# A change to a kernel

A Trainium2 kernel in raw Bass. Each change is traced through the code before it is run; then its result is given, and at the end why.

## The inputs

The reference program's inputs, by name, type and shape:

~~~text
x: float32 [4, 512, 256]
cond_2048: float32 [4, 512]
L0_cond_ln_g: float32 [256]
L0_cond_ln_b: float32 [256]
L0_cond_ada_w: float32 [768, 512]
L0_cond_ada_b: float32 [768]
L0_cond_in_proj_w: float32 [1024, 256]
L0_cond_conv_w: float32 [512, 4]
L0_cond_conv_b: float32 [512]
L0_cond_x_proj_w: float32 [96, 512]
L0_cond_dt_proj_w: float32 [512, 64]
L0_cond_dt_proj_b: float32 [512]
L0_cond_A_log: float32 [512, 16]
L0_cond_D_param: float32 [512]
L0_cond_out_proj_w: float32 [256, 512]
~~~

## The kernel

This version passes the check below. Lines that stand in the diff are not repeated here, as marked.

~~~python
import concourse.bass as bass
from concourse import mybir
from contextlib import ExitStack
def mamba_block(nc, x_rows, x_cols, c_cols, vectors, ada_w, in_x_w, in_z_w, x_proj_w, dt_proj_w, out_w, out_cols):
    F32 = mybir.dt.float32
    ALU = mybir.AluOpType
    ACT = mybir.ActivationFunctionType
    P = 128
    BATCHES, T, D = x_rows.shape
    DC = D // P
    KT = T // P
    DI = in_x_w.shape[2]
    C = DI // P
    E_DBL = x_proj_w.shape[2]
    R = dt_proj_w.shape[0] - 1
    N = (E_DBL - R) // 2
    TAPS = 4
    CC = c_cols.shape[1]
    EA = ada_w.shape[2] // P
    EPS = 1e-5
    U = N * C
    at = {}
    col = 0
    for name, width in (("ln_g", DC), ("ln_b", DC), ("ada_b", EA), ("conv_w", C * TAPS), ("conv_b", C),
                        ("d_param", C), ("a_log", C * N)):
        at[name] = col
        col += width
    VCOLS = col
    LAG = 5
# ... lines 30 to 35 stand in the diff
            return ctx.enter_context(nc.sbuf_tensor(name, shape, dt))
        def sem(name):
            return ctx.enter_context(nc.semaphore(name))
        vec = sb("vec", [P, VCOLS])
        w_x = sb("w_x", [P, DC, DI])
        w_z = sb("w_z", [P, DC, DI])
        w_xp = sb("w_xp", [P, C, E_DBL])
        w_dt = sb("w_dt", [R + 1, DI])
        w_out = sb("w_out", [P, C, D])
        ident = sb("ident", [P, P])
        v_buf = sb("v_buf", [P, RV, KT, DI])
        w_ada = v_buf[:].rearrange("p a k d -> p (a k d)")[:, 0:CC * EA * P].rearrange("p (c e) -> p c e", c=CC)
        cond = sb("cond", [P, CC, BATCHES])
        cond_s = sb("cond_s", [P, CC, BATCHES])
# ... lines 50 to 55 stand in the diff
        xt_sb = sb("xt_sb", [P, DC, T])
        stats = sb("stats", [P, KT, 6])
        mean_var = sb("mean_var", [P, KT, 2])
        var_eps = sb("var_eps", [P, KT])
        minus_half = sb("minus_half", [P, KT])
        rstd = sb("rstd", [P, KT])
        xh = sb("xh", [P, KT, D])
        xn = sb("xn", [P, 2, DC, T])
        u = sb("u", [P, C, T])
        dt_rank = sb("dt_rank", [R + 1, T])
        bc = sb("bc", [P, T])
        soft = sb("soft", [P, 2, T])
        dt = sb("dt", [P, 2, C, T])
        dtu = sb("dtu", [P, C, T])
        du = u
        dtu_rows = sb("dtu_rows", [P, 2, KT, DI])
        bc_rows = sb("bc_rows", [P, 2, KT, 2 * N])
        z_rows = sb("z_rows", [P, KT, DI])
        c_rep = sb("c_rep", [P, RC, T])
        d_a = sb("d_a", [P, RA, T])
        h = sb("h", [P, RH, T])
        prod = sb("prod", [P, RP, T])
        yg = sb("yg", [P, KT, DI])
        yg_cols = sb("yg_cols", [P, C, T])
        o_sb = sb("o_sb", [P, DC, T])
# ... lines 81 to 89 stand in the diff
        loaded_w_dt = sem("loaded_w_dt")
        loaded_w_out = sem("loaded_w_out")
        loaded_vec = sem("loaded_vec")
        loaded_x = [sem(f"loaded_x{i}") for i in range(2)]
        loaded_xt = sem("loaded_xt")
# ... lines 95 to 113 stand in the diff
        tap_ready = sem("tap_ready")
        conv_step = sem("conv_step")
        u_ready = sem("u_ready")
        sp_step = sem("sp_step")
        sp_ready = sem("sp_ready")
        dtu_ready = sem("dtu_ready")
        du_ready = sem("du_ready")
        v_act = sem("v_act")
# ... lines 122 to 127 stand in the diff
        gated = sem("gated")
        order = []
        def put(pos, engine, *what):
            order.append((pos, len(order), engine, what))
# ... lines 132 to 217 stand in the diff
            sp.dma_start(x_sb[:, 1], x_rows[1].rearrange("(k p) d -> p k d", p=P)).then_inc(loaded_x[1], 16)
            sp.dma_start(w_z[:], in_z_w).then_inc(loaded_w_z, 16)
            sp.dma_start(w_out[:], out_w).then_inc(loaded_w_out, 16)
            sp.dma_start(xt_sb[:], x_cols[0].rearrange("(i p) t -> p i t", p=P)).then_inc(loaded_xt, 16)
            for what in work_of("sp"):
                if what[0] == "xp":
                    b = what[2]
                    sp.wait_ge(taken["xp"], b + 1)
                    sp.dma_start(c_dram[b], bc[R + N:R + 2 * N, :]).then_inc(c_stored, 16)
                    if b + 2 < BATCHES:
                        sp.wait_ge(xh_ready, b + 1)
                        sp.dma_start(x_sb[:, b % 2], x_rows[b + 2].rearrange("(k p) d -> p k d", p=P)).then_inc(loaded_x[b % 2], 16)
                elif what[0] == "load_c":
                    b, n = what[1:]
                    s = b * N + n
                    sp.wait_ge(c_stored, 16 * (b + 1))
                    if s >= RC:
# ... lines 235 to 244 stand in the diff
        @block.gpsimd
        def _(pool):
            nc.gpsimd.memset(ident[:], 0.0).then_inc(ident_zero, 1)
            pool.wait_ge(ident_zero, 1)
            nc.gpsimd.affine_select(out=ident[:], in_=ident[:], compare_op=ALU.not_equal, fill=1.0, base=0,
                                    pattern=[[-1, P]], channel_multiplier=1).then_inc(ident_ready, 1)
            nc.gpsimd.memset(minus_half[:], -0.5).then_inc(ident_ready, 1)
            pool.wait_ge(ident_ready, 2)
            nc.gpsimd.memset(dt_rank[R:R + 1, :], 1.0).then_inc(ident_ready, 1)
            pool.wait_ge(ident_ready, 3)
            for what in work_of("pool"):
                if what[0] == "unit":
                    b, n, c = what[1:]
                    i = unit_no(b, n, c)
                    s = b * N + n
                    if c == 0:
                        pool.wait_ge(c_loaded[s % RC], 16 * (s // RC + 1))
                    pool.wait_ge(scan_done, i + 1)
                    if i >= RP:
                        pool.wait_ge(sum_done, i - RP + 1)
                    nc.gpsimd.tensor_tensor(prod[:, i % RP, :], h[:, i % RH, :], c_rep[:, s % RC, :], ALU.mult).then_inc(prod_ready, 1)
                elif what[0] == "rstd":
# ... lines 267 to 273 stand in the diff
                        pool.wait_ge(made["du"], nth("du", KT - 1, b - 1))
                    nc.gpsimd.tensor_tensor(dtu[:, c, :], dt[:, b % 2, c, :], u[:, c, :], ALU.mult).then_inc(dtu_ready, 1)
# ... lines 276 to 294 stand in the diff
                        last = nc.tensor.transpose(ps[:, k * P:(k + 1) * P], xh[:, k, j * P:(j + 1) * P], ident[:])
                elif kind == "in":
                    if first:
                        pe.wait_ge(loaded_w_x, 16)
                        pe.wait_ge(taken["xt"], nth("xt", DC - 1, b))
                    last = nc.tensor.matmul(ps[:], lhsT=w_x[:, step, j * P:(j + 1) * P], rhs=xn[:, b % 2, step, :],
                                            start=first, stop=final)
                elif kind == "z":
                    if first:
                        pe.wait_ge(loaded_w_z, 16)
                    last = nc.tensor.matmul(ps[:], lhsT=xn[:, b % 2, step, j * P:(j + 1) * P], rhs=w_z[:, step, :],
                                            start=first, stop=final)
# ... lines 307 to 335 stand in the diff
                    last.then_inc(made[kind], 1)
# ... lines 337 to 372 stand in the diff
            src, dst = dtu_rows[:, b % 2, k, :], v_buf[:, (b * N + n) % RV, k, :]
            if eng is nc.scalar:
                op = nc.scalar.activation(dst, src, ACT.Copy, scale=scale)
            else:
# ... lines 377 to 403 stand in the diff
                        act.wait_ge(mod_ready, 1)
                    if b > 1:
                        act.wait_ge(made["z"], nth("z", KT - 1, b - 2))
                    nc.scalar.activation(xn[:, b % 2, j, :], ps[:], ACT.Identity, scale=ln_scale[:, j, b:b + 1],
# ... lines 408 to 427 stand in the diff
                    if i >= 2:
                        act.wait_ge(dt_ready, i - 1)
                    nc.scalar.activation(soft[:, i % 2, :], ps[:], ACT.Abs).then_inc(sp_step, 1)
                    act.wait_ge(sp_step, 2 * i + 1)
                    nc.scalar.activation(soft[:, i % 2, :], soft[:, i % 2, :], ACT.Exp, scale=-1.0).then_inc(sp_step, 1)
                    act.wait_ge(sp_step, 2 * i + 2)
# ... lines 434 to 501 stand in the diff
                    last.then_inc(ln_step, 1)
                    dve.wait_ge(ln_step, 3 * b + 1)
                    for k in range(KT):
                        last = nc.vector.bn_aggr(mean_var[:, k, :], stats[:, k, :])
                    last.then_inc(ln_step, 1)
                    dve.wait_ge(ln_step, 3 * b + 2)
                    nc.vector.tensor_scalar(var_eps[:], mean_var[:, :, 1], EPS, None, ALU.add).then_inc(ln_step, 1)
                elif kind == "xh":
                    dve.wait_ge(rstd_ready, b + 1)
                    if b > 0:
                        dve.wait_ge(made["xt"], nth("xt", DC - 1, b - 1))
                    for k in range(KT):
                        last = nc.vector.tensor_scalar(xh[:, k, :], x_sb[:, b % 2, k, :], mean_var[:, k, 0:1],
# ... lines 515 to 521 stand in the diff
                        dve.wait_ge(conv_step, (TAPS - 2) * (b * C + j) + delay - 1)
                    w = at["conv_w"] + j * TAPS + TAPS - 1 - delay
                    nc.vector.scalar_tensor_tensor(u[:, j, delay:T], ps[:, 0:T - delay], vec[:, w:w + 1], u[:, j, delay:T],
# ... lines 525 to 578 stand in the diff
    import concourse.bacc as bacc
    from concourse import mybir
    from concourse.bass_utils import run_bass_kernel_spmd
    w = {k.removeprefix("L0_cond_"): np.asarray(v) for k, v in inputs.items()}
    P = 128
    def chunks(a):
        return np.ascontiguousarray(np.moveaxis(a.reshape(a.shape[0] // P, P, *a.shape[1:]), 0, 1))
    x = w["x"]
    DI = w["in_proj_w"].shape[0] // 2
    names = ["ln_g", "ln_b", "ada_b", "conv_w", "conv_b", "D_param", "A_log"]
    laid = {
        "x_rows": x,
        "x_cols": x.transpose(0, 2, 1),
        "c_cols": chunks(w["cond_2048"].T),
        "vectors": np.concatenate([chunks(w[n]).reshape(P, -1) for n in names], axis=1),
        "ada_w": chunks(w["ada_w"].T),
        "in_x_w": chunks(w["in_proj_w"][:DI].T),
        "in_z_w": chunks(w["in_proj_w"][DI:].T),
        "x_proj_w": chunks(w["x_proj_w"].T),
        "dt_proj_w": np.concatenate([w["dt_proj_w"].T, w["dt_proj_b"][None, :]], axis=0),
        "out_w": chunks(w["out_proj_w"].T),
    }
    nc = bacc.Bacc("TRN2", target_bir_lowering=False, num_devices=1)
    arrays, args = {}, []
    for name in _INS:
        a = np.ascontiguousarray(laid[name])
        arrays[f"in_{name}"] = a
        args.append(nc.dram_tensor(f"in_{name}", a.shape, mybir.dt.from_np(a.dtype), kind="ExternalInput").ap())
    B, T, D = x.shape
    args.append(nc.dram_tensor("out_cols", (B, D, T), mybir.dt.float32, kind="ExternalOutput").ap())
    mamba_block(nc, *args)
    r = run_bass_kernel_spmd(nc, [arrays], core_ids=[0])
    return np.ascontiguousarray(r.results[0]["out_cols"].transpose(0, 2, 1))
~~~

## The check

Each version is built for the chip and then run in the instruction-level simulator with its race detector on. The run must end, and the outputs must be finite and agree with the reference within bounds. A version can fail by a data race, a semaphore race, a deadlock, NaN or inf, wrong values, a read of memory that it has not written, or a refusal by the build. The simulator fills memory that was never written with NaN and refuses most reads of bytes that still belong to an earlier tile.

## Change 1, to the kernel above

~~~diff
--- before.py
+++ after.py
@@ -30,6 +30,7 @@
     RA, RH, RP = 4, 4, LAG + 2
     RV, RC = 3, 5
     DVE_V = (7, 9, 12, 14)
+    S = BATCHES * N
     ctx = ExitStack()
     with ctx:
         def sb(name, shape, dt=F32):
@@ -50,6 +51,7 @@
         ada = sb("ada", [P, EA, BATCHES])
         ln_scale = sb("ln_scale", [P, DC, BATCHES])
         ln_shift = sb("ln_shift", [P, DC, BATCHES])
+        pick_b = sb("pick_b", [P, P])
         a_exp = sb("a_exp", [P, C * N])
         a_neg = sb("a_neg", [P, C * N])
         x_sb = sb("x_sb", [P, 2, KT, D])
@@ -81,9 +83,9 @@
         c_dram = nc.dram_tensor("c_dram", [BATCHES, N, T], F32, kind="Internal").ap()
         y_ps = [ctx.enter_context(nc.psum_tensor(f"y_ps{k}", [P, DI], F32)) for k in range(KT)]
         dbu_ps = [ctx.enter_context(nc.psum_tensor(f"dbu_ps{i}", [P, T], F32)) for i in range(2)]
-        work_ps = [ctx.enter_context(nc.psum_tensor(f"work_ps{i}", [P, T], F32)) for i in range(2)]
+        work_ps = [ctx.enter_context(nc.psum_tensor(f"work_ps{i}", [P, T], F32)) for i in range(2)] + y_ps + dbu_ps
         loaded_c = sem("loaded_c")
-        loaded_ada_w = sem("loaded_ada_w")
+        loaded_ada_w = [sem(f"loaded_ada_w{i}") for i in range(2)]
         loaded_w_x = sem("loaded_w_x")
         loaded_w_z = sem("loaded_w_z")
         loaded_w_xp = sem("loaded_w_xp")
@@ -95,19 +97,22 @@
         c_stored = sem("c_stored")
         c_loaded = [sem(f"c_loaded{i}") for i in range(RC)]
         out_stored = sem("out_stored")
+        pick_ready = sem("pick_ready")
         ident_zero = sem("ident_zero")
         ident_ready = sem("ident_ready")
         cond_ready = sem("cond_ready")
         ada_mm = sem("ada_mm")
         mod_step = sem("mod_step")
         mod_ready = sem("mod_ready")
+        ada_read = sem("ada_read")
         a_exp_ready = sem("a_exp_ready")
         a_ready = sem("a_ready")
-        KINDS = {"xt": DC, "in": C, "z": KT, "xp": 1, "dt": C, "bct": 1, "du": KT, "yt": C, "o": DC}
+        KINDS = {"xt": DC, "in": C, "z": KT, "xp": 1, "dt": C, "bct": 1, "b_rep": 1, "du": KT, "yt": C, "o": DC}
         STEPS = {"in": DC, "z": DC, "xp": C, "o": C}
         made = {k: sem(f"{k}_made") for k in KINDS}
         taken = {k: sem(f"{k}_taken") for k in KINDS}
         dt_ready = taken["dt"]
+        rank_ready = sem("rank_ready")
         ln_step = sem("ln_step")
         rstd_ready = sem("rstd_ready")
         xh_ready = sem("xh_ready")
@@ -122,6 +127,7 @@
         v_dve = sem("v_dve")
         da_ready = sem("da_ready")
         dbu_ready = sem("dbu_ready")
+        dbu_first = sem("dbu_first")
         scan_done = sem("scan_done")
         prod_ready = sem("prod_ready")
         sum_done = sem("sum_done")
@@ -132,86 +138,142 @@
         bank_of = {}
         AA = 2
         def put_stage(pos, bank, kind, j, b, behind=(("act", AA),)):
-            bank_of[kind, j, b] = bank
+            bank_of[kind, j, b] = work_ps[bank]
             for step in range(STEPS.get(kind, 1)):
                 put(pos - (STEPS.get(kind, 1) - 1 - step) * 0.9, "pe", kind, j, b, step)
             for engine, lag in behind:
                 put(pos + lag, engine, kind, j, b)
+        def first_prologue():
+            put(-99, "dve", "stats", 0, 0)
+            put(-98, "pool", "rstd", 0, 0)
+            put(-97, "dve", "xh", 0, 0)
+            put(-96, "pe", "ada", 0, 2 * DC)
+            put(-96, "dve", "mod")
+            for i in range(DC):
+                put_stage(-95 + 0.1 * i, i, "xt", i, 0, (("act", 0),))
+            put(-94, "pe", "ada", 2 * DC, EA)
+            put(-83, "dve", "ada_gate")
+            for c in range(C):
+                on_pe = -90 + 2 * c
+                put_stage(on_pe, 2 + c, "in", c, 0, (("act", 1),))
+                for delay in range(1, TAPS):
+                    put(on_pe + 1, "dve", "tap", c, 0, delay)
+                put(on_pe + 3.5, "act", "silu_u", c, 0)
+            for k in range(2):
+                put_stage(-83 + k, k, "z", k, 0, (("act", 2.6),))
+            put(-79, "act", "exp_table", 0, 0)
+            put(-78.9, "act", "a_exp")
+            put(-78.1, "dve", "a_neg")
+            put_stage(-79, 7, "xp", 0, 0, (("dve", 0), ("sp", 0)))
+            put_stage(-77.4, 0, "bct", 0, 0, (("act", 2.9),))
+            put_stage(-77.3, 1, "b_rep", 0, 0, ())
+            for c in range(C):
+                on_pe = -78 + (c if c else 0)
+                put_stage(on_pe, 2 + c, "dt", c, 0, (("act", 0.4), ("dve", 1)))
+                put(on_pe + 1, "dve", "dtu", c, 0)
+                put(on_pe + 1, "dve", "first_dbu", c)
+            for k in range(KT):
+                put_stage(-73 + 0.1 * k, (0, 6, 7, 1)[k], "du", k, 0, (("act", 0),))
+            for c in range(C):
+                put(c + 0.5, "dve", "du", c, 0)
         def prologue(at, b):
-            put(at - 8, "dve", "stats", 0, b)
-            put(at - 7.5, "pool", "rstd", 0, b)
-            put(at - 2, "dve", "xh", 0, b)
+            late = 6 if b == 1 else 0
+            put(at - 8 + 1.5 * late, "dve", "stats", 0, b)
+            put(at - 7.5 + 1.5 * late, "pool", "rstd", 0, b)
+            put(at - 2 + late, "dve", "xh", 0, b)
             for i in range(DC):
-                put_stage(at + i, i % 2, "xt", i, b)
+                put_stage(at + i + late, i % 2, "xt", i, b)
             for c in range(C):
-                put_stage(at + 4 + 3.5 * c, c % 2, "in", c, b)
+                on_pe = at + (8 + 3.2 * c if late else 4 + 3.5 * c)
+                put_stage(on_pe, c % 2, "in", c, b)
                 for delay in range(1, TAPS):
-                    put(at + 4 + 3.5 * c + AA + 0.5, "dve", "tap", c, b, delay)
+                    put(on_pe + AA + 0.5, "dve", "tap", c, b, delay)
             put(at + 22.4, "act", "silu_table", 0, b)
-            put(at + 22.6, "act", "silu_u", 0, b)
+            for c in range(C):
+                put(at + 22.6, "act", "silu_u", c, b)
             put(at + 22.8, "act", "exp_table", 0, b)
             put_stage(at + 25.7, 0, "xp", 0, b, (("act", AA), ("sp", 5)))
             put_stage(at + 29, 1, "bct", 0, b)
             for c in range(C):
                 on_pe = at + 29.5 + 3 * c
-                put_stage(on_pe, c % 2, "dt", c, b, (("act", AA), ("dve", AA + 1), ("pool", AA + 2)))
+                put_stage(on_pe, c % 2, "dt", c, b, (("act", AA), ("dve", AA + 1)))
+                put(on_pe + AA + 2, "pool", "dtu", c, b)
                 put(at + 54 + c, "dve", "du", c, b)
             for k in range(KT):
                 put_stage(at + (49, 52, 52.8, 55.8)[k], k % 2, "du", k, b)
         def z_stage(at, b):
-            for k in range(KT):
+            for k in range(KT) if b else range(2, KT):
                 put_stage(at + (18, 20.5, 22, 22.3)[k], k % 2, "z", k, b, ())
                 put(at + (22.5 if k < 2 else 22.7), "act", "z", k, b)
             if b + 1 == BATCHES:
                 put(at + 22.4, "act", "silu_table", 0, b)
                 put(at + 22.8, "act", "exp_table", 0, b)
         def epilogue(at, b):
+            early = 37.5 if b + 2 == BATCHES else 0
             for c in range(C):
-                put_stage(at + (41.5, 44.5, 45, 48)[c], c % 2, "yt", c, b)
+                put_stage(at + (41.5, 44.5, 45, 48)[c] - early, c % 2, "yt", c, b)
             for i in range(DC):
-                put_stage(at + 60 + 3.4 * i, i % 2, "o", i, b, (("dve", 1), ("sp", 2)))
-        prologue(-U, 0)
-        put(-1, "act", "v", 0, 0)
+                put_stage(at + 58.7 + 3.3 * i - 1.19 * early, i % 2, "o", i, b, (("dve", 1), ("sp", 2)))
+        units = [(s // N, s % N, c) for s in range(S - 2) for c in range(C)]
+        units += [(s // N, s % N, c) for c in range(C) for s in (S - 2, S - 1)]
+        place = {unit: i for i, unit in enumerate(units)}
+        first_prologue()
         for b in range(BATCHES):
             if b + 1 < BATCHES:
                 prologue(b * U, b + 1)
             z_stage(b * U, b)
             if b > 0:
                 epilogue(b * U, b - 1)
-            for n in range(N):
-                s = b * N + n
-                put(-1 if s < RC else (s - RC + 1) * C + 0.5, "sp", "load_c", b, n)
-                for c in range(C):
-                    i = s * C + c
-                    for engine in ("act", "pe", "dve", "pool"):
-                        put(i, engine, "unit", b, n, c)
-                    if n == 0 and c == 0:
-                        put(i + LAG, "pe", "start", b)
-                    put(i + LAG, "pe", "sum", b, n, c)
-            put((b + 1) * U - 1 + LAG, "dve", "gate", b)
-        epilogue(BATCHES * U, BATCHES - 1)
+        for s in range(S):
+            put(-1 if s < RC else (s - RC + 1) * C + 0.5, "sp", "load_c", s // N, s % N)
+        for i, (b, n, c) in enumerate(units):
+            lag = LAG if i < len(units) - 2 * C else 3
+            for engine in ("act", "pe", "dve", "pool"):
+                put(i, engine, "unit", b, n, c)
+            if n == 0:
+                put(i + LAG, "pe", "start", b, c)
+            put(i + lag, "pe", "sum", b, n, c)
+            if n == N - 1:
+                put(i + lag + 0.1, "dve", "gate", b, c)
+                if b == BATCHES - 1:
+                    put_stage(i + lag + 0.5, 2 + c, "yt", c, b, (("act", 0),))
+                    for k in range(DC):
+                        bank_of["o", k, b] = work_ps[k]
+                        put(i + lag + 1, "pe", "o", k, b, c)
+        for i in range(DC):
+            put(S * C + 9, "dve", "o", i, BATCHES - 1)
+            put(S * C + 9, "sp", "o", i, BATCHES - 1)
+        for s in range(1, S):
+            b, n = s // N, s % N
+            for k in range(KT):
+                put((s - (2 if s == S - 1 else 1)) * C + k + 0.01 if s > 1 else -72.9 + 0.1 * k, "dve" if n in DVE_V or s == 1 else "act", "v", b, n, k)
         order.sort(key=lambda o: o[:2])
         def work_of(engine):
             return [what for _, _, e, what in order if e == engine]
         before = {}
-        last = {0: None, 1: None}
+        last = [None] * len(work_ps)
         for what in work_of("pe"):
             if what[0] in KINDS and what[3] == 0:
                 key = what[:3]
-                before[key], last[bank_of[key]] = last[bank_of[key]], key
+                bank = work_ps.index(bank_of[key])
+                before[key], last[bank] = last[bank], key
         def nth(kind, j, b):
             return b * KINDS[kind] + j + 1
         def unit_no(b, n, c):
-            return (b * N + n) * C + c
-        def v_count(b, n, on_dve):
-            per = len(DVE_V) if on_dve else N - len(DVE_V)
-            return b * per + sum((m in DVE_V) == on_dve for m in range(n + 1))
+            return place[b, n, c]
+        def v_engine(s):
+            return "dve" if s % N in DVE_V or s == 1 else "act"
+        v_ready = {"act": v_act, "dve": v_dve}
+        def v_count(s, engine):
+            return sum(v_engine(i) == engine for i in range(1, s + 1))
+        def dbu_count(i):
+            return i + 1 - C
         block = ctx.enter_context(nc.Block())
         @block.sync
         def _(sp):
-            sp.dma_start(x_sb[:, 0], x_rows[0].rearrange("(k p) d -> p k d", p=P)).then_inc(loaded_x[0], 16)
             sp.dma_start(cond[:], c_cols).then_inc(loaded_c, 16)
             sp.dma_start(vec[:], vectors).then_inc(loaded_vec, 16)
+            sp.dma_start(x_sb[:, 0], x_rows[0].rearrange("(k p) d -> p k d", p=P)).then_inc(loaded_x[0], 16)
             sp.dma_start(w_x[:], in_x_w).then_inc(loaded_w_x, 16)
             sp.dma_start(w_xp[:], x_proj_w).then_inc(loaded_w_xp, 16)
             sp.dma_start(w_dt[:], dt_proj_w).then_inc(loaded_w_dt, 16)
@@ -235,10 +297,10 @@
                         sp.wait_ge(prod_ready, (s - RC + 1) * C)
                     sp.dma_start(c_rep[:, s % RC, :], c_dram[b, n:n + 1, :].broadcast_to([P, T])).then_inc(c_loaded[s % RC], 16)
                 elif what[0] == "o":
-                    i, b = what[1:]
-                    sp.wait_ge(taken["o"], nth("o", i, b))
-                    sp.dma_start(out_cols[b, i * P:(i + 1) * P, :], o_sb[:, i, :]).then_inc(out_stored, 16)
-                    if i == DC - 1 and b + 1 < BATCHES:
+                    k, b = what[1:]
+                    sp.wait_ge(taken["o"], nth("o", k, b))
+                    sp.dma_start(out_cols[b, k * P:(k + 1) * P, :], o_sb[:, k, :]).then_inc(out_stored, 16)
+                    if k == DC - 1 and b + 1 < BATCHES:
                         sp.dma_start(xt_sb[:], x_cols[b + 1].rearrange("(i p) t -> p i t", p=P)).then_inc(loaded_xt, 16)
             sp.wait_ge(c_stored, 16 * BATCHES)
             sp.wait_ge(out_stored, 16 * DC * BATCHES)
@@ -267,7 +329,7 @@
                     b = what[2]
                     pool.wait_ge(ln_step, 3 * b + 3)
                     nc.gpsimd.tensor_tensor(rstd[:], var_eps[:], minus_half[:], ALU.pow).then_inc(rstd_ready, 1)
-                elif what[0] == "dt":
+                elif what[0] == "dtu":
                     c, b = what[1:]
                     pool.wait_ge(dt_ready, nth("dt", c, b))
                     if b > 0:
@@ -276,19 +338,21 @@
         @block.tensor
         def _(pe):
             pe.wait_ge(ident_ready, 3)
-            pe.wait_ge(loaded_ada_w, 16)
-            pe.wait_ge(cond_ready, 1)
-            for m in range(EA):
-                for k in range(CC):
-                    last = nc.tensor.matmul(dbu_ps[0][:, m * BATCHES:(m + 1) * BATCHES], lhsT=w_ada[:, k, m * P:(m + 1) * P],
-                                            rhs=cond_s[:, k, :], start=(k == 0), stop=(k == CC - 1))
-            last.then_inc(ada_mm, 1)
+            def ada_products(first, last):
+                for m in range(first, last):
+                    for k in range(CC):
+                        op = nc.tensor.matmul(dbu_ps[1 if m < 2 * DC else 0][:, m * BATCHES:(m + 1) * BATCHES], lhsT=w_ada[:, k, m * P:(m + 1) * P],
+                                              rhs=cond_s[:, k, :], start=(k == 0), stop=(k == CC - 1))
+                op.then_inc(ada_mm, 1)
             def stage(kind, j, b, step):
-                ps = work_ps[bank_of[kind, j, b]]
+                ps = bank_of[kind, j, b]
                 was = before[kind, j, b]
                 first, final = step == 0, step == STEPS.get(kind, 1) - 1
                 if first and was is not None:
-                    pe.wait_ge(taken[was[0]], nth(*was))
+                    if was[0] == "b_rep":
+                        pe.wait_ge(dbu_first, C)
+                    else:
+                        pe.wait_ge(taken[was[0]], nth(*was))
                 if kind == "xt":
                     pe.wait_ge(xh_ready, b + 1)
                     for k in range(KT):
@@ -307,29 +371,34 @@
                 elif kind == "xp":
                     if first:
                         pe.wait_ge(loaded_w_xp, 16)
-                        pe.wait_ge(u_ready, b + 1)
+                    pe.wait_ge(u_ready, nth("in", step, b))
                     last = nc.tensor.matmul(ps[0:E_DBL, :], lhsT=w_xp[:, step, :], rhs=u[:, step, :], start=first, stop=final)
                 elif kind == "dt":
                     pe.wait_ge(loaded_w_dt, 16)
-                    pe.wait_ge(taken["xp"], nth("xp", 0, b))
+                    pe.wait_ge(rank_ready, b + 1)
                     last = nc.tensor.matmul(ps[:], lhsT=w_dt[:, j * P:(j + 1) * P], rhs=dt_rank[:], start=True, stop=True)
                 elif kind == "bct":
                     pe.wait_ge(taken["xp"], nth("xp", 0, b))
                     for k in range(KT):
                         last = nc.tensor.transpose(ps[:, k * 2 * N:(k + 1) * 2 * N], bc[R:E_DBL, k * P:(k + 1) * P],
                                                    ident[R:E_DBL, R:E_DBL])
+                elif kind == "b_rep":
+                    pe.wait_ge(pick_ready, 1)
+                    last = nc.tensor.matmul(ps[:], lhsT=pick_b[R:E_DBL, :], rhs=bc[R:E_DBL, :], start=True, stop=True)
                 elif kind == "du":
+                    if b == 0 and ps is dbu_ps[0]:
+                        pe.wait_ge(ada_read, 1)
                     pe.wait_ge(dtu_ready, nth("dt", C - 1, b))
                     for c in range(C):
                         last = nc.tensor.transpose(ps[:, c * P:(c + 1) * P], dtu[:, c, j * P:(j + 1) * P], ident[:])
                 elif kind == "yt":
-                    pe.wait_ge(gated, KT * (b + 1))
+                    pe.wait_ge(gated, nth("yt", j, b))
                     for k in range(KT):
                         last = nc.tensor.transpose(ps[:, k * P:(k + 1) * P], yg[:, k, j * P:(j + 1) * P], ident[:])
                 elif kind == "o":
                     if first:
                         pe.wait_ge(loaded_w_out, 16)
-                        pe.wait_ge(taken["yt"], nth("yt", C - 1, b))
+                    pe.wait_ge(taken["yt"], nth("yt", step, b))
                     last = nc.tensor.matmul(ps[:], lhsT=w_out[:, step, j * P:(j + 1) * P], rhs=yg_cols[:, step, :],
                                             start=first, stop=final)
                 if final:
@@ -337,36 +406,41 @@
             for what in work_of("pe"):
                 if what[0] in KINDS:
                     stage(*what)
+                elif what[0] == "ada":
+                    pe.wait_ge(loaded_ada_w[0 if what[1] == 0 else 1], 16)
+                    pe.wait_ge(cond_ready, 1)
+                    ada_products(*what[1:])
                 elif what[0] == "unit":
                     b, n, c = what[1:]
                     i = unit_no(b, n, c)
+                    if i < C:
+                        continue
                     if c == 0:
-                        on_dve = n in DVE_V
-                        pe.wait_ge(v_dve if on_dve else v_act, v_count(b, n, on_dve))
-                    if i == 0:
-                        pe.wait_ge(mod_step, 1)
-                    if i >= 2:
+                        s = b * N + n
+                        pe.wait_ge(v_ready[v_engine(s)], v_count(s, v_engine(s)))
+                    if i < C + 2:
+                        pe.wait_ge(taken["du"], KT)
+                    else:
                         pe.wait_ge(scan_done, i - 1)
                     for k in range(KT):
                         last = nc.tensor.transpose(dbu_ps[i % 2][:, k * P:(k + 1) * P], v_buf[:, (b * N + n) % RV, k, c * P:(c + 1) * P], ident[:])
                     last.then_inc(dbu_ready, 1)
                 elif what[0] == "start":
-                    b = what[1]
-                    pe.wait_ge(du_ready, nth("dt", C - 1, b))
-                    for k in range(KT):
-                        if b > 0:
-                            pe.wait_ge(gated, KT * (b - 1) + k + 1)
-                        for c in range(C):
-                            nc.tensor.matmul(y_ps[k][:, c * P:(c + 1) * P], lhsT=du[:, c, k * P:(k + 1) * P], rhs=ident[:],
-                                             is_transpose=True, start=(c == 0), stop=False, skip_group_check=True)
+                    b, c = what[1:]
+                    pe.wait_ge(du_ready, nth("dt", c, b))
+                    if b > 0:
+                        pe.wait_ge(gated, C * (b - 1) + c + 1)
+                    for k in range(KT):
+                        nc.tensor.matmul(y_ps[c][:, k * P:(k + 1) * P], lhsT=du[:, c, k * P:(k + 1) * P], rhs=ident[:],
+                                         is_transpose=True, start=(k == 0), stop=False, skip_group_check=True)
                 elif what[0] == "sum":
                     b, n, c = what[1:]
                     i = unit_no(b, n, c)
                     pe.wait_ge(prod_ready, i + 1)
                     for k in range(KT):
-                        last = nc.tensor.matmul(y_ps[k][:, c * P:(c + 1) * P], lhsT=prod[:, i % RP, k * P:(k + 1) * P],
+                        last = nc.tensor.matmul(y_ps[c][:, k * P:(k + 1) * P], lhsT=prod[:, i % RP, k * P:(k + 1) * P],
                                                 rhs=ident[:], is_transpose=True, start=False,
-                                                stop=(n == N - 1 and c == C - 1), skip_group_check=True)
+                                                stop=(n == N - 1 and k == KT - 1), skip_group_check=True)
                     last.then_inc(sum_done, 1)
         def scale_by_b(eng, done, b, n, k):
             scale = bc_rows[:, b % 2, k, n:n + 1]
@@ -377,27 +451,37 @@
                 op = nc.vector.tensor_scalar(dst, src, scale, None, ALU.mult)
             if k == KT - 1:
                 op.then_inc(done, 1)
-        def next_v(b, n):
-            return (b, n + 1) if n + 1 < N else (b + 1, 0)
+        def b_scaling(eng, on, b, n, k):
+            s = b * N + n
+            on.wait_ge(taken["du"], nth("du", k, b))
+            if k == 0:
+                on.wait_ge(taken["bct"], b + 1)
+                if s > RV:
+                    on.wait_ge(dbu_ready, dbu_count((s - RV + 1) * C - 1))
+                elif s == RV:
+                    on.wait_ge(scan_done, C)
+                else:
+                    on.wait_ge(ada_mm, 2)
+            scale_by_b(eng, v_ready[v_engine(s)], b, n, k)
         @block.scalar
         def _(act):
-            act.dma_start(w_ada, ada_w).then_inc(loaded_ada_w, 16)
+            act.dma_start(w_ada[:, :, 0:2 * D], ada_w[:, :, 0:2 * D]).then_inc(loaded_ada_w[0], 16)
+            act.dma_start(w_ada[:, :, 2 * D:], ada_w[:, :, 2 * D:]).then_inc(loaded_ada_w[1], 16)
+            nc.scalar.preload_act_table_set("silu_and_others")
             act.wait_ge(loaded_c, 16)
             nc.scalar.activation(cond_s[:], cond[:], ACT.Silu).then_inc(cond_ready, 1)
-            nc.scalar.preload_act_table_set("natural_log_exp_and_others")
-            act.wait_ge(loaded_vec, 16)
-            nc.scalar.activation(a_exp[:], vec[:, at["a_log"]:at["a_log"] + C * N], ACT.Exp).then_inc(a_exp_ready, 1)
-            def stage(kind, j, b):
+            def stage(kind, j=0, b=0):
                 if kind == "silu_u":
-                    for c in range(C):
-                        act.wait_ge(taken["in"], nth("in", c, b))
-                        last = nc.scalar.activation(u[:, c, :], u[:, c, :], ACT.Silu)
-                    last.then_inc(u_ready, 1)
+                    act.wait_ge(taken["in"], nth("in", j, b))
+                    nc.scalar.activation(u[:, j, :], u[:, j, :], ACT.Silu).then_inc(u_ready, 1)
+                    return
+                if kind == "a_exp":
+                    nc.scalar.activation(a_exp[:], vec[:, at["a_log"]:at["a_log"] + C * N], ACT.Exp).then_inc(a_exp_ready, 1)
                     return
                 if kind in ("silu_table", "exp_table"):
                     nc.scalar.preload_act_table_set("silu_and_others" if kind == "silu_table" else "natural_log_exp_and_others")
                     return
-                ps = work_ps[bank_of[kind, j, b]]
+                ps = bank_of[kind, j, b]
                 act.wait_ge(made[kind], nth(kind, j, b))
                 if kind == "xt":
                     if b == 0 and j == 0:
@@ -408,20 +492,20 @@
                                          bias=ln_shift[:, j, b:b + 1]).then_inc(taken["xt"], 1)
                 elif kind == "in":
                     if b > 0:
-                        act.wait_ge(sum_done, unit_no(b - 1, 0, 0) + 1)
+                        act.wait_ge(sum_done, unit_no(b - 1, 0, j) + 1)
                     w = at["conv_w"] + j * TAPS + TAPS - 1
                     nc.scalar.activation(u[:, j, :], ps[:], ACT.Identity, scale=vec[:, w:w + 1],
                                          bias=vec[:, at["conv_b"] + j:at["conv_b"] + j + 1]).then_inc(tap_ready, 1)
                 elif kind == "z":
                     if b > 0:
-                        act.wait_ge(gated, KT * b)
+                        act.wait_ge(gated, C * b)
                     nc.scalar.activation(z_rows[:, j, :], ps[:], ACT.Silu).then_inc(taken["z"], 1)
                 elif kind == "xp":
                     if b > 0:
                         act.wait_ge(made["dt"], nth("dt", C - 1, b - 1))
                         act.wait_ge(made["bct"], nth("bct", 0, b - 1))
                         act.wait_ge(c_stored, 16 * b)
-                    nc.scalar.copy(dt_rank[0:R, :], ps[0:R, :])
+                    nc.scalar.copy(dt_rank[0:R, :], ps[0:R, :]).then_inc(rank_ready, 1)
                     nc.scalar.copy(bc[R:E_DBL, :], ps[R:E_DBL, :]).then_inc(taken["xp"], 1)
                 elif kind == "dt":
                     i = b * C + j
@@ -434,68 +518,73 @@
                     nc.scalar.activation(soft[:, i % 2, :], soft[:, i % 2, :], ACT.Ln, bias=1.0).then_inc(sp_ready, 1)
                 elif kind == "bct":
                     if b >= 2:
-                        act.wait_ge(v_dve, v_count(b - 2, N - 1, True))
-                        act.wait_ge(v_act, v_count(b - 2, N - 1, False))
+                        for engine in ("act", "dve"):
+                            act.wait_ge(v_ready[engine], v_count((b - 1) * N - 1, engine))
                     nc.scalar.copy(bc_rows[:, b % 2].rearrange("p k n -> p (k n)"), ps[:, 0:KT * 2 * N]).then_inc(taken["bct"], 1)
                 elif kind == "du":
                     if b >= 2:
-                        act.wait_ge(v_dve, v_count(b - 2, N - 1, True))
-                        act.wait_ge(v_act, v_count(b - 2, N - 1, False))
+                        for engine in ("act", "dve"):
+                            act.wait_ge(v_ready[engine], v_count((b - 1) * N - 1, engine))
                     nc.scalar.copy(dtu_rows[:, b % 2, j, :], ps[:]).then_inc(taken["du"], 1)
                 elif kind == "yt":
                     if b > 0:
                         act.wait_ge(made["o"], nth("o", DC - 1, b - 1))
                     nc.scalar.copy(yg_cols[:, j, :], ps[:]).then_inc(taken["yt"], 1)
-            def v_waits(b, n):
-                act.wait_ge(taken["bct"], b + 1)
-                act.wait_ge(taken["du"], nth("du", KT - 1, b))
-                if b * N + n >= RV:
-                    act.wait_ge(dbu_ready, (b * N + n - RV + 1) * C)
+            for what in work_of("act"):
+                if what[0] == "v":
+                    b_scaling(nc.scalar, act, *what[1:])
+                elif what[0] != "unit":
+                    stage(*what)
                 else:
-                    act.wait_ge(ada_mm, 1)
-            for what in work_of("act"):
-                if what[0] not in ("v", "unit"):
-                    stage(*what)
-                elif what[0] == "v":
-                    v_waits(0, 0)
-                    for k in range(KT):
-                        scale_by_b(nc.scalar, v_act, 0, 0, k)
-                elif what[0] == "unit":
                     b, n, c = what[1:]
                     i = unit_no(b, n, c)
                     if i == 0:
                         act.wait_ge(a_ready, 1)
-                        act.wait_ge(dt_ready, C)
-                    if n == 0 and c == 0:
-                        act.wait_ge(dt_ready, nth("dt", C - 1, b))
+                    if n == 0:
+                        act.wait_ge(dt_ready, nth("dt", c, b))
                     if i >= RA:
                         act.wait_ge(scan_done, i - RA + 1)
                     nc.scalar.activation(d_a[:, i % RA, :], dt[:, b % 2, c, :], ACT.Exp,
                                          scale=a_neg[:, c * N + n:c * N + n + 1]).then_inc(da_ready, 1)
-                    nb, nn = next_v(b, n)
-                    if nb < BATCHES and nn not in DVE_V:
-                        if c == 0:
-                            v_waits(nb, nn)
-                        scale_by_b(nc.scalar, v_act, nb, nn, c)
         @block.vector
         def _(dve):
-            dve.wait_ge(loaded_vec, 16)
-            dve.wait_ge(ada_mm, 1)
-            ab = vec[:, at["ada_b"]:at["ada_b"] + EA].unsqueeze(2).broadcast_to([P, EA, BATCHES])
-            nc.vector.tensor_tensor(ada[:], dbu_ps[0][:, 0:EA * BATCHES].rearrange("p (m b) -> p m b", m=EA), ab,
-                                    ALU.add).then_inc(mod_step, 1)
-            dve.wait_ge(mod_step, 1)
-            g = vec[:, at["ln_g"]:at["ln_g"] + DC].unsqueeze(2).broadcast_to([P, DC, BATCHES])
-            lb = vec[:, at["ln_b"]:at["ln_b"] + DC].unsqueeze(2).broadcast_to([P, DC, BATCHES])
-            scale, shift = ada[:, DC:2 * DC, :], ada[:, 0:DC, :]
-            nc.vector.scalar_tensor_tensor(ln_scale[:], scale, 1.0, g, ALU.add, ALU.mult)
-            nc.vector.scalar_tensor_tensor(ln_shift[:], scale, 1.0, lb, ALU.add, ALU.mult).then_inc(mod_step, 1)
-            dve.wait_ge(mod_step, 2)
-            nc.vector.tensor_tensor(ln_shift[:], ln_shift[:], shift, ALU.add).then_inc(mod_ready, 1)
-            dve.wait_ge(a_exp_ready, 1)
-            nc.vector.tensor_scalar(a_neg[:], a_exp[:], -1.0, None, ALU.mult).then_inc(a_ready, 1)
-            def stage(kind, j, b, delay=0):
-                if kind == "stats":
+            mod_ps, gate_ps = (ps[:, 0:EA * BATCHES].rearrange("p (m b) -> p m b", m=EA) for ps in (dbu_ps[1], dbu_ps[0]))
+            def spread(name, lo, width):
+                return vec[:, at[name] + lo:at[name] + lo + width].unsqueeze(2).broadcast_to([P, width, BATCHES])
+            def stage(kind, j=0, b=0, delay=0):
+                if kind == "mod":
+                    dve.wait_ge(loaded_vec, 16)
+                    dve.wait_ge(ada_mm, 1)
+                    nc.vector.tensor_tensor(ada[:, 0:2 * DC, :], mod_ps[:, 0:2 * DC, :], spread("ada_b", 0, 2 * DC),
+                                            ALU.add).then_inc(mod_step, 1)
+                    dve.wait_ge(mod_step, 1)
+                    shift, scale = ada[:, 0:DC, :], ada[:, DC:2 * DC, :]
+                    nc.vector.scalar_tensor_tensor(ln_scale[:], scale, 1.0, spread("ln_g", 0, DC), ALU.add, ALU.mult)
+                    nc.vector.scalar_tensor_tensor(ln_shift[:], scale, 1.0, spread("ln_b", 0, DC), ALU.add,
+                                                   ALU.mult).then_inc(mod_step, 1)
+                    dve.wait_ge(mod_step, 2)
+                    nc.vector.tensor_tensor(ln_shift[:], ln_shift[:], shift, ALU.add).then_inc(mod_ready, 1)
+                elif kind == "ada_gate":
+                    dve.wait_ge(ada_mm, 2)
+                    nc.vector.tensor_tensor(ada[:, 2 * DC:, :], gate_ps[:, 2 * DC:, :], spread("ada_b", 2 * DC, DC),
+                                            ALU.add).then_inc(ada_read, 1)
+                elif kind == "a_neg":
+                    dve.wait_ge(a_exp_ready, 1)
+                    nc.vector.tensor_scalar(a_neg[:], a_exp[:], -1.0, None, ALU.mult).then_inc(a_ready, 1)
+                elif kind == "xp":
+                    ps = bank_of[kind, j, b]
+                    dve.wait_ge(made["xp"], 1)
+                    dve.wait_ge(ident_ready, 3)
+                    nc.vector.tensor_copy(dt_rank[0:R, :], ps[0:R, :]).then_inc(rank_ready, 1)
+                    nc.vector.tensor_copy(bc[R:E_DBL, :], ps[R:E_DBL, :]).then_inc(taken["xp"], 1)
+                elif kind == "first_dbu":
+                    dve.wait_ge(made["b_rep"], 1)
+                    dve.wait_ge(dtu_ready, j + 1)
+                    if j == 0:
+                        dve.wait_ge(ada_mm, 2)
+                    nc.vector.tensor_tensor(v_buf[:, 0, j, :], dtu[:, j, :], bank_of["b_rep", 0, 0][:],
+                                            ALU.mult).then_inc(dbu_first, 1)
+                elif kind == "stats":
                     dve.wait_ge(loaded_x[b % 2], 16 * (b // 2 + 1))
                     for k in range(KT):
                         last = nc.vector.bn_stats(stats[:, k, :], x_sb[:, b % 2, k, :])
@@ -515,7 +604,7 @@
                                                        rstd[:, k:k + 1], ALU.subtract, ALU.mult)
                     last.then_inc(xh_ready, 1)
                 elif kind == "tap":
-                    ps = work_ps[bank_of["in", j, b]]
+                    ps = bank_of["in", j, b]
                     if delay == 1:
                         dve.wait_ge(tap_ready, nth("in", j, b))
                     else:
@@ -525,54 +614,56 @@
                                                    ALU.mult, ALU.add).then_inc(taken["in"] if delay == TAPS - 1 else conv_step, 1)
                 elif kind == "dt":
                     i = b * C + j
-                    ps = work_ps[bank_of[kind, j, b]]
+                    ps = bank_of[kind, j, b]
                     dve.wait_ge(sp_ready, i + 1)
                     if b >= 2 and j == 0:
                         dve.wait_ge(da_ready, unit_no(b - 2, N - 1, C - 1) + 1)
                     nc.vector.scalar_tensor_tensor(dt[:, b % 2, j, :], ps[:], 0.0, soft[:, i % 2, :], ALU.max,
                                                    ALU.add).then_inc(dt_ready, 1)
+                elif kind == "dtu":
+                    dve.wait_ge(dt_ready, nth("dt", j, b))
+                    nc.vector.tensor_tensor(dtu[:, j, :], dt[:, b % 2, j, :], u[:, j, :], ALU.mult).then_inc(dtu_ready, 1)
                 elif kind == "du":
                     dve.wait_ge(dtu_ready, nth("dt", j, b))
                     nc.vector.tensor_scalar(du[:, j, :], u[:, j, :], vec[:, at["d_param"] + j:at["d_param"] + j + 1], None,
                                             ALU.mult).then_inc(du_ready, 1)
                 elif kind == "o":
-                    ps = work_ps[bank_of[kind, j, b]]
+                    ps = bank_of[kind, j, b]
                     dve.wait_ge(made["o"], nth("o", j, b))
                     dve.wait_ge(loaded_xt, 16 * (b + 1))
                     if b > 0:
                         dve.wait_ge(out_stored, 16 * DC * b)
-                    nc.vector.scalar_tensor_tensor(o_sb[:, j, :], ps[:], ada[:, 2 * DC + j, b:b + 1], xt_sb[:, j, :],
-                                                   ALU.mult, ALU.add).then_inc(taken["o"], 1)
+                    nc.vector.scalar_tensor_tensor(o_sb[:, j, :], ps[:], ada[:, 2 * DC + j, b:b + 1], xt_sb[:, j, :], ALU.mult,
+                                                   ALU.add).then_inc(taken["o"], 1)
+            dve.wait_ge(ident_ready, 3)
+            nc.vector.tensor_copy(pick_b[R:E_DBL, :], ident[R:E_DBL, R:R + 1].broadcast_to([2 * N, P])).then_inc(pick_ready, 1)
             for what in work_of("dve"):
-                if what[0] not in ("unit", "gate"):
-                    stage(*what)
+                if what[0] == "v":
+                    b_scaling(nc.vector, dve, *what[1:])
                 elif what[0] == "unit":
                     b, n, c = what[1:]
                     i = unit_no(b, n, c)
-                    dve.wait_ge(dbu_ready, i + 1)
+                    if i < C:
+                        dve.wait_ge(dbu_first, i + 1)
+                    else:
+                        dve.wait_ge(dbu_ready, dbu_count(i))
                     dve.wait_ge(da_ready, i + 1)
                     if i >= RH:
                         dve.wait_ge(prod_ready, i - RH + 1)
-                    nc.vector.tensor_tensor_scan(h[:, i % RH, :], d_a[:, i % RA, :], dbu_ps[i % 2][:], 0.0, ALU.mult,
+                    dbu = v_buf[:, 0, c, :] if i < C else dbu_ps[i % 2][:]
+                    nc.vector.tensor_tensor_scan(h[:, i % RH, :], d_a[:, i % RA, :], dbu, 0.0, ALU.mult,
                                                  ALU.add).then_inc(scan_done, 1)
-                    nb, nn = next_v(b, n)
-                    if nb < BATCHES and nn in DVE_V:
-                        if c == 0:
-                            dve.wait_ge(taken["bct"], nb + 1)
-                            dve.wait_ge(taken["du"], nth("du", KT - 1, nb))
-                            if nb * N + nn >= RV:
-                                dve.wait_ge(dbu_ready, (nb * N + nn - RV + 1) * C)
-                            else:
-                                dve.wait_ge(ada_mm, 1)
-                        scale_by_b(nc.vector, v_dve, nb, nn, c)
                 elif what[0] == "gate":
-                    b = what[1]
-                    dve.wait_ge(sum_done, U * (b + 1))
-                    if b > 0:
-                        dve.wait_ge(made["yt"], nth("yt", C - 1, b - 1))
+                    b, c = what[1:]
+                    dve.wait_ge(sum_done, unit_no(b, N - 1, c) + 1)
+                    if b > 0:
+                        dve.wait_ge(made["yt"], nth("yt", c, b - 1))
                     dve.wait_ge(taken["z"], nth("z", KT - 1, b))
-                    for k in range(KT):
-                        nc.vector.tensor_tensor(yg[:, k, :], y_ps[k][:], z_rows[:, k, :], ALU.mult).then_inc(gated, 1)
+                    own = slice(c * P, (c + 1) * P)
+                    nc.vector.tensor_tensor(yg[:, :, own], y_ps[c][:].rearrange("p (k d) -> p k d", k=KT), z_rows[:, :, own],
+                                            ALU.mult).then_inc(gated, 1)
+                else:
+                    stage(*what)
 _INS = ["x_rows", "x_cols", "c_cols", "vectors", "ada_w", "in_x_w", "in_z_w", "x_proj_w", "dt_proj_w", "out_w"]
 def kernel(**inputs):
     import numpy as np
~~~

### Trace

1. Diff by hunk.
- Constants: `S = BATCHES * N`; new SBUF `pick_b` [128,128].
- `work_ps` grows to eight entries: 0-1 work, 2-5 `y_ps`, 6-7 `dbu_ps`. `loaded_ada_w` becomes a pair; `pick_ready`, `ada_read`, `rank_ready`, `dbu_first` and kind `b_rep` are new.
- Scheduling: `first_prologue`, shifted prologue and epilogue, last two scan steps interleaved by c, per-c start/gate, `v` as its own entry, PE counts offset by `dbu_count`.
- SP: load order. Pool: `dt` renamed `dtu`, batches 1 and up.
- PE: split ada products, `b_rep`, per-step waits, `y_ps[c]` holding k blocks.
- ACT: split weight load, per-c `u_ready`, `b_scaling`.
- DVE: the head becomes stages; `xp`, `first_dbu`, `dtu` and the per-c gate are new.

2. Shapes. `y_ps[c]` is cut into `k d` with KT blocks of 128, while `v_buf[:, 0, j, :]` (DI) receives `dtu[:, j, :]` (T). Eight one-bank tensors and `range(KT)` indexed as `c` fit T = DI = 512, so KT = C = 4. The bank tables fit DC = 2; N = 16 and U = 64. `pick_b` adds 512 bytes.

3. Ada split. The first call writes m < 4 into `dbu_ps[1]`, then raises `ada_mm` to 1; the second writes `dbu_ps[0]`, raising it to 2. `mod` waits 1 and reads bank 7; the gate waits 2 and reads bank 6. Does `xp` overwrite bank 7 before `mod` has read it? `xp` waits `u_ready`, which descends from `xt`, and that waits `mod_ready`, raised after `mod` reads. `du` k=1 uses bank 6 and waits `ada_read`. Both reuses are ordered.

4. The ACT wait on `loaded_vec` is gone, yet `a_exp` and `in` read `vec`. ACT's first `xt` waits `mod_ready`; DVE raises it after `dve.wait_ge(loaded_vec, 16)`. Ordered through DVE.

5. Does `b_rep` read `bc` too early? Its own branch waits only `pick_ready`, but PE order is dt0 (-78), bct (-77.4), b_rep (-77.3), and bct waits `taken["xp"]`. `pick_b[R:E_DBL, :]` copies column R of the identity, one at partition R, so the product broadcasts `bc[R]`, the n=0 row of B. Every row contracted is written. Bank 1 was z 1, waited through `before`; its next user, `du` k=3, waits `dbu_first` 4.

6. First-prologue progress. PE runs z0, z1, xp steps at -81.7 to -79, dt0, bct, b_rep, dt1-3, then du. ACT runs silu_u 3 at -80.5, z at -80.4 and -79.4, table, a_exp, dt from -77.6, bct at -74.5. DVE runs xp at -79, a_neg, then dt/dtu/first_dbu per c from -77. `first_dbu` 0 needs `b_rep`, which needs z 1 taken; nothing there depends on a later DVE item. No cycle.

7. Two engines now increment `rank_ready`, `taken["xp"]` and `dtu_ready`. Can they meet one wait? ACT's batch 1 copy waits `made["dt"]` and `made["bct"]` of batch 0, both descended from DVE's increments. Pool's first `dtu` waits `dt_ready` 5, raised by DVE after its four `dtu`, and `made["du"]`. The increments are ordered. That `made["du"]` also covers `first_dbu` reading `dtu`, since du k=3 waited `dbu_first` 4.

8. `v_buf` slots. `first_dbu` fills slot 0 after `ada_mm` 2, and units 0-3 scan it directly after `dbu_first` i+1. s=1 fills slot 1 on DVE, s=2 slot 2 on ACT, both after `ada_mm` 2. s=3 reuses slot 0 after `scan_done` 4. s=4 waits `dbu_count(7)` = 4, meaning transposes of units 4-7 are complete. PE unit 4 waits `v_dve` 1. Units 4 and 5 wait all four du taken; unit 6 waits `scan_done` 5. At the end s=S-1 waits units of S-4, which precede the interleaving.

9. `y_ps[c]`. `start` clears with k==0; k=1..3 then overwrite cleared bits. The Trainium skill's PSUM page says one `first_mm` clears the whole bank and an fp32 transpose sets bits, so the later sums add. For b=0 the bank last held dt c; `du_ready` comes after DVE's dt read, which itself followed ACT's Abs through `sp_ready`. Later starts wait `gated` C*(b-1)+c+1. `in` for the next batch overwrites u[j] after sum (b-1,0,j), which follows start j on PE.

10. The tail: is the sum order still unit order? Let M = S*C. Sum M-10 sits at M-5, M-9 at M-4 (lag 5), M-8 at M-5 and M-7 at M-4 (lag 3). PE therefore runs M-10, M-8, M-9, M-7: out of order. Pool unit M-2 reuses the `prod` slot of M-9 and waits `sum_done` M-8, a value that sum M-8 reaches before sum M-9 runs. Is that a race? Pool also waits `scan_done` M-1; that scan waits `dbu_ready` for unit M-2, whose transposes sit on PE after sum M-9. The TensorE page says matmuls start and complete in program order. The read is finished before Pool writes. Gate c=0 waits M-6, reached only after all four sums.

11. Final yt and o. For i = M-7: sum at M-4, gate M-3.9, yt on PE and ACT at M-3.5, o step 0 at M-3. DVE's gate needs scans through M-4, whose PE work follows the sum; ACT and Pool have issued what they need. yt c writes `y_ps[c]` after gate c has raised `gated`. The two o groups interleave in banks 0 and 1, one each, so neither clears the other's bits. The same holds for the last z's: they are taken long before.

12. Multi-step groups check only step 0 against `before`. Early epilogue: o0 on bank 0 from 11.4 to 14.1, o1 on bank 1 to 17.4, z0 from 17.1, z1 from 19.6; the last yt is at 10.5. Batch 1's prologue: in 3 ends 17.6 on bank 1, z 2 and z 3 at 21.1-22.3 on different banks, xp from 23. Normal o0 from 56, after du at 55.8 on bank 1. No overlap inside a bank.

13. Batch 1 progress: PE `in` at 7.1 waits both xt taken, the second at ACT position 9. ACT unit 8 needs scan 4, and its v for s=3 needs scan 3; PE unit 4 is already issued. `xh` sits at DVE 4, ahead of unit 4. It moves on.

14. Remaining: `ada` gate columns are read by DVE's o; PE waited `ada_read` and DVE later waited `taken["du"]`, so the write is ordered. Per-c gate reads all KT z rows after `taken["z"]` 4(b+1).

15. Weighed: the riskiest access is Pool's `prod` write at unit M-2 against out-of-order sum M-9; `dve.wait_ge(dbu_ready, dbu_count(i))` together with PE order closes it. No traced step leaves a fault, so the forecast is a pass, with residual doubt in the counts of the reordered tail.

Verdict before the run: it passes the check (chance of passing: 77 in 100).

### Result

The version passed the check.

## Why change 1 passed

A near version deadlocked:

~~~text
DeadlockException: Deadlock detected!
simulate(): machine quiescent with 5 timeline(s) still parked — deadlock:
  Core 0: DVE waits for PE, PE waits for DVE.
  Core 0: DVE is stuck at I-7163 (EventSemaphore, just before kernel.py:654): dbu_ready (Sem163) is 208 and must be >= 209. PE I-3957 (Matmult, kernel.py:426) would add 1, but comes 10 instructions after I-3945, where PE is stuck; 43 more instructions would add to it.
  Core 0: PE is stuck at I-3945 (EventSemaphore, just before kernel.py:369): o_taken (Sem148) is 5 and must be >= 6. DVE I-7168 (TensorScalarPtr, kernel.py:636) would add 1, but comes 3 instructions after I-7163, where DVE is stuck; 2 more instructions would add to it.
[cut]
~~~

From that version to this one:

~~~diff
--- before.py
+++ after.py
@@ -210,9 +210,9 @@
                 put(at + 22.8, "act", "exp_table", 0, b)
         def epilogue(at, b):
-            early = 35.5 if b + 2 == BATCHES else 0
+            early = 37.5 if b + 2 == BATCHES else 0
             for c in range(C):
                 put_stage(at + (41.5, 44.5, 45, 48)[c] - early, c % 2, "yt", c, b)
             for i in range(DC):
-                put_stage(at + 58.7 + 3.3 * i - 1.2 * early, i % 2, "o", i, b, (("dve", 1), ("sp", 2)))
+                put_stage(at + 58.7 + 3.3 * i - 1.19 * early, i % 2, "o", i, b, (("dve", 1), ("sp", 2)))
         units = [(s // N, s % N, c) for s in range(S - 2) for c in range(C)]
         units += [(s // N, s % N, c) for c in range(C) for s in (S - 2, S - 1)]
~~~

A tight place is the early epilogue of batch 2 beside the last batch's `z` stages. `z` 1 reuses bank 1 after `o` 1, so PE waits on `taken["o"]`, which DVE raises. Each engine runs its list in `pos` order.

In the near version, offsets from the last batch's start put `o` 1 at 58.7 + 3.3 − 1.2·35.5 = 19.4 on PE and 20.4 on DVE. `z` 1 starts at 19.6 on PE, and unit 212 sits at 20 on both engines. PE therefore waits in `z` 1 before issuing unit 212's transposes, while DVE waits for unit 212 before reaching `o` 1. The message shows this: `dbu_ready` 208 against 209 is `dbu_count(212)`, and `o_taken` 5 against 6 is `nth("o", 1, 2)`.

With `early = 37.5` and `1.19 * early`, `o` 1 falls at 17.375 on PE and 18.375 on DVE, ahead of unit 211 at 19. DVE's preceding unit 210 has its PE transposes at 18, before `z` 1 at 19.6, so the wait can be met. The earlier `yt` 3, at 10.5 on PE and 12.5 on ACT, still precedes `o` 0's last step at 14.075.

The rule comes from the code's order lists and the message: a wait's producer must not queue behind an instruction that needs work the waiter issues later.

On a chip. No chip run of this version is shown, and a pass in the simulator leaves that open.

The trace in hindsight. The forecast was right, but its reasons miss the risk in the early epilogue. Step 12 came closest: "o1 on bank 1 to 17.4, z0 from 17.1, z1 from 19.6" recounts correctly. It tests only overlap inside a bank and never places DVE's `o` 1, at 18.375, against its units, though that ordering separates this version from the near one. 

Step 10's out-of-order sums recount correctly: `sum_done` reaches M−8 before sum M−9, and `dbu_ready` with PE order protects the `prod` slot. Steps 6, 11 and 13 test progress only in the first prologue, in the tail and in batch 1. N = 16 in step 2 is not derived there; the message's unit 212, offset 20 from 192, agrees with it. The pass settles the tail counts for the simulator.

To carry over. When hand-set positions in per-engine order lists move, check for every reused bank that the releasing instruction on the other engine stands ahead of any work there that needs instructions the waiting engine issues later. Absence of overlap inside the bank does not show this.
